# A change to a kernel

A Trainium2 kernel in Tile for eight cores. Each change is traced through the code before it is run; then its result is given, and at the end why.

## The inputs

From the reference program:

~~~python
kernel_name = 'mk_conv_seq_d1_conv_nchw256_40551f'
~~~

The reference program's inputs, by name, type and shape, before any split over the cores:

~~~text
x: bfloat16 [16, 256, 96, 96]
L0_conv_prototypes: bfloat16 [1, 16, 256]
L0_conv_pos_embed: bfloat16 [1, 256, 64, 64]
L0_conv_q_w: bfloat16 [256, 256]
L0_conv_q_b: bfloat16 [256]
L0_conv_k_w: bfloat16 [256, 256]
L0_conv_k_b: bfloat16 [256]
L0_conv_v_w: bfloat16 [256, 256]
L0_conv_v_b: bfloat16 [256]
L0_conv_out_w: bfloat16 [256, 256]
L0_conv_out_b: bfloat16 [256]
L0_conv_dw_w: bfloat16 [256, 1, 3, 3]
L0_conv_bn_g: bfloat16 [256]
L0_conv_bn_b: bfloat16 [256]
L0_conv_bn_mean: bfloat16 [256]
L0_conv_bn_var: bfloat16 [256]
L0_conv_gn_g: bfloat16 [256]
L0_conv_gn_b: bfloat16 [256]
~~~

## The kernel

This version passes the check below. Lines that stand in the diff are not repeated here, as marked.

~~~python
import numpy as np
import ml_dtypes
import concourse.bass as bass
from concourse import mybir
from concourse.expressions_rust import smax, smin
from concourse.libnrt import PhysicalAddress
from concourse.replica_groups import get_dma_mask_from_physical, logical_to_physical_core_id
BF = mybir.dt.bfloat16
F32 = mybir.dt.float32
ACT = mybir.ActivationFunctionType
ALU = mybir.AluOpType
AX = mybir.AxisListType
ET = mybir.EngineType
# ... lines 14 to 24 stand in the diff
    return {}
def _consts():
    ident = np.eye(128, dtype=np.float32)
    s0 = np.zeros((128, 98), np.float32)
    s1 = np.zeros((128, 98), np.float32)
    for w in range(96):
        s0[w, w + 1] = 1
        s1[w, w] = 1
    u6 = np.zeros((128, 96), np.float32)
    for w in range(96):
        k, r = divmod(w, 3)
        for j, v in {0: ((2 * k - 1, 1), (2 * k, 5)), 1: ((2 * k, 3), (2 * k + 1, 3)),
                     2: ((2 * k + 1, 5), (2 * k + 2, 1))}[r]:
            u6[min(max(j, 0), 63), w] += v
    e = np.zeros((128, 2, 256), np.float32)
    mo = np.zeros((128, 2), np.float32)
    for j in range(2):
        for r in range(4):
            dy = r - j
            for p in range(P):
                if 0 <= dy <= 2:
                    e[dy * 3 + 0, j, r * 16 + p] = 1
                    e[dy * 3 + 1, j, 64 + r * 16 + p] = 1
                    e[dy * 3 + 2, j, 128 + r * 16 + p] = 1
                if dy == 1:
                    mo[64 + r * 16 + p, j] = 1
    cb = np.concatenate([ident, s0, s1, u6, e.reshape(128, 512)], axis=1).astype(ml_dtypes.bfloat16)
    blk = np.kron(np.eye(4, dtype=np.float32), np.ones((32, 32), np.float32)) / (32.0 * HW)
    cf = np.concatenate([blk, mo], axis=1).astype(np.float32)
    m = np.ones((8, 14), np.float32)
    m[0, 0] = 0
    m[7, 13] = 0
    return cb, cf, m
def kernel(tc, ins, outs):
    nc = tc.nc
    out = outs[0]
    x = ins["x"]
    I = {k[len("L0_conv_"):]: v for k, v in ins.items() if k.startswith("L0_conv_")}
    cbn, cfn, mn = _consts()
    cb_d = nc.inline_tensor(cbn, name="cst_b")
    cf_d = nc.inline_tensor(cfn, name="cst_f")
    m_d = nc.inline_tensor(mn, name="cst_m")
    from contextlib import ExitStack
    with ExitStack() as es:
        sb = es.enter_context(tc.sbuf_pool(name="sb", bufs=1))
        wk = es.enter_context(tc.sbuf_pool(name="wk", bufs=2))
        pcv = es.enter_context(tc.psum_pool(name="pcv", bufs=2))
# ... lines 72 to 79 stand in the diff
        plm = sb.tile([96, SR * 16], BF, name="plm")
        PLB = sb.tile([96, 8, SR * 16], BF, name="PLB")
        cb = sb.tile([128, cbn.shape[1]], BF, name="cb")
# ... lines 83 to 142 stand in the diff
            t = wk.tile([128, n], F32, name="rt" + tag)
            nc.vector.tensor_scalar(out=y[:].bitcast(I32), in0=v.bitcast(I32), scalar1=1, scalar2=None, op0=ALU.arith_shift_right)
            nc.vector.tensor_scalar(out=y[:].bitcast(I32), in0=y[:].bitcast(I32), scalar1=-1.0, scalar2=float(0x5F3759DF), op0=ALU.mult, op1=ALU.add)
            for _ in range(3):
                nc.vector.tensor_tensor(out=t[:], in0=y[:], in1=y[:], op=ALU.mult)
                nc.vector.scalar_tensor_tensor(out=t[:], in0=t[:], scalar=-0.5, in1=v, op0=ALU.mult, op1=ALU.mult)
                nc.vector.scalar_tensor_tensor(out=y[:], in0=t[:], scalar=1.5, in1=y[:], op0=ALU.add, op1=ALU.mult)
            return y
        ones = sb.tile([1, 128], BF, name="ones")
        nc.vector.memset(ones[:], 1.0)
        kb_bc = sb.tile([128, 2, 16], BF, name="kb_bc")
        vb_bc = sb.tile([128, 2, 128], BF, name="vb_bc")
        for h in range(2):
            nc.vector.tensor_copy(out=kb_bc[:, h, :], in_=vc[:, 0, h:h + 1].broadcast_to([128, 16]))
            nc.vector.tensor_copy(out=vb_bc[:, h, :], in_=vc[:, 1, h:h + 1].broadcast_to([128, 128]))
        protT = sb.tile([128, 2, 16], BF, name="protT")
        for h in range(2):
# ... lines 160 to 166 stand in the diff
                nc.tensor.matmul(t[:], lhsT=kw[:, d, h * 128:(h + 1) * 128], rhs=qw[:, d, :], start=d == 0, stop=d == 1)
            nc.vector.tensor_copy(out=Msb[:, h, :], in_=t[:])
        AT = sb.tile([128, 2, 16], BF, name="AT")
        a0 = sb.tile([1, 16], BF, name="a0")
        for h in range(3):
            n, cs = (128, slice(h * 128, (h + 1) * 128)) if h < 2 else (1, slice(C, C + 1))
            t = pm.tile([128, 16], F32, name="pm")
            for d in range(2):
                nc.tensor.matmul(t[0:n, :], lhsT=Msb[:, d, cs], rhs=protT[:, d, :], start=d == 0, stop=False)
            for d in range(2):
                nc.tensor.matmul(t[0:n, :], lhsT=qw[:, d, cs], rhs=kb_bc[:, d, :], start=False, stop=d == 1)
            nc.vector.tensor_scalar(out=AT[:, h, :] if h < 2 else a0[:], in0=t[0:n, :], scalar1=SCALE, scalar2=None, op0=ALU.mult)
        t = pm.tile([64, 10, 16], F32, name="pm")
        for i in range(10):
            for h in range(2):
                nc.tensor.matmul(t[:, i, :], lhsT=posA[:, h, i, :], rhs=AT[:, h, :], start=h == 0, stop=False)
            nc.tensor.matmul(t[:, i, :], lhsT=ones[:, 0:64], rhs=a0[:], start=False, stop=True)
        GA = sb.tile([64, 160], BF, name="GA")
        nc.vector.tensor_copy(out=GA[:], in_=t[:].rearrange("p i q -> p (i q)"))
        t = pm.tile([96, 160], F32, name="pm")
        nc.tensor.matmul(t[:], lhsT=U6, rhs=GA[:], start=True, stop=True)
        t6 = sb.tile([96, 5, 2, 16], F32, name="t6")
        nc.vector.tensor_scalar(out=t6[:].rearrange("p a b q -> p (a b q)"), in0=t[:], scalar1=1.0 / 36, scalar2=None, op0=ALU.mult)
        t3 = sb.tile([96, 4, 16], F32, name="t3")
        nc.vector.tensor_scalar(out=t3[:], in0=t6[:, 1:5, 0, :], scalar1=3.0, scalar2=None, op0=ALU.mult)
        PLA = sb.tile([96, 15, 16], F32, name="PLA")
        plv = PLA[:].rearrange("p (k r) q -> p k r q", r=3)
        nc.vector.scalar_tensor_tensor(out=plv[:, :, 0, :], in0=t6[:, :, 0, :], scalar=5.0, in1=t6[:, :, 1, :], op0=ALU.mult, op1=ALU.add)
# ... lines 195 to 201 stand in the diff
                nc.tensor.transpose(t[:, c, :], ow[:, c, d * 128:(d + 1) * 128], ident)
            nc.scalar.copy(out=owT[:, d, :], in_=t[:].rearrange("p c q -> p (c q)"))
        M2 = sb.tile([128, 2, C], BF, name="M2")
        for h in range(2):
            t = pm.tile([128, C], F32, name="pm")
            for d in range(2):
                nc.tensor.matmul(t[:], lhsT=vw[:, d, h * 128:(h + 1) * 128], rhs=owT[:, d, :], start=d == 0, stop=d == 1)
            nc.scalar.copy(out=M2[:, h, :], in_=t[:])
        t = pm.tile([128, C], F32, name="pm")
        protR = sb.tile([128, 2, 8, 16], BF, name="protR")
        for h in range(2):
            nc.vector.tensor_copy(out=protR[:, h], in_=protT[:, h:h + 1, :].broadcast_to([128, 8, 16]))
        for d in range(2):
            nc.tensor.matmul(t[:], lhsT=protR[:, d].rearrange("p a q -> p (a q)"), rhs=M2[:, d, :], start=d == 0, stop=False)
        for d in range(2):
            nc.tensor.matmul(t[:], lhsT=vb_bc[:, d, :], rhs=owT[:, d, :], start=False, stop=False)
        nc.tensor.matmul(t[:], lhsT=ones[:], rhs=obr[:], start=False, stop=True)
        VR = sb.tile([128, C], F32, name="VR")
        nc.vector.tensor_copy(out=VR[:], in_=t[:])
        vf = sb.tile([128, len(names), 2], F32, name="vf")
        nc.vector.tensor_copy(out=vf[:], in_=vc[:])
        inv = sb.tile([128, 2], F32, name="inv")
        beta = sb.tile([128, 2], F32, name="beta")
        nc.vector.tensor_scalar(out=inv[:], in0=vf[:, 5, :], scalar1=EPS, scalar2=None, op0=ALU.add)
        nc.vector.tensor_tensor(out=inv[:], in0=rsqrt(inv[:], 2, "2")[:], in1=vf[:, 2, :], op=ALU.mult)
        nc.vector.tensor_tensor(out=beta[:], in0=inv[:], in1=vf[:, 4, :], op=ALU.mult)
        nc.vector.tensor_tensor(out=beta[:], in0=vf[:, 3, :], in1=beta[:], op=ALU.subtract)
        dws = sb.tile([128, 2, 9], BF, name="dws")
        dwT = sb.tile([9, C], BF, name="dwT")
        for h in range(2):
            nc.vector.tensor_scalar(out=dws[:, h, :], in0=dwr[:, h, :], scalar1=inv[:, h:h + 1], scalar2=None, op0=ALU.mult)
            t = pm.tile([9, 128], BF, name="pm")
            nc.tensor.transpose(t[:], dws[:, h, :], ident)
            nc.vector.tensor_copy(out=dwT[:, h * 128:(h + 1) * 128], in_=t[:])
        W1, W2, WO = [], [], []
        for j in range(2):
            w1 = sb.tile([128, C], BF, name=f"w1_{j}")
            w2_ = sb.tile([128, C], BF, name=f"w2_{j}")
            wo = sb.tile([128, C], BF, name=f"wo_{j}")
            t = pm.tile([128, 2, C], F32, name="pm")
            nc.tensor.matmul(t[:, 0, :], lhsT=E[j][:, 0:128], rhs=dwT[:], start=True, stop=True)
            nc.tensor.matmul(t[:, 1, :], lhsT=E[j][:, 128:256], rhs=dwT[:], start=True, stop=True)
            nc.vector.tensor_tensor(out=w1[:], in0=t[:, 0, :], in1=VR[:], op=ALU.mult)
            nc.vector.tensor_tensor(out=w2_[:], in0=t[:, 1, :], in1=VR[:], op=ALU.mult)
            nc.scalar.activation(out=wo[:], in_=VR[:], func=ACT.Copy, scale=mo[j])
            W1.append(w1)
            W2.append(w2_)
            WO.append(wo)
        def softmax(xt, rows, pl, attn_out, mask=None):
            n = len(rows)
            lg = pm.tile([96, n, 16], F32, name="pm")
            for r in range(n):
                for h in range(2):
                    nc.tensor.matmul(lg[:, r, :], lhsT=rows[r][h], rhs=AT[:, h, :], start=h == 0, stop=h == 1)
            L = wk.tile([96, 24, 16], F32, name="L")
            s = wk.tile([96, 24], F32, name="s")
            nc.vector.tensor_tensor(out=L[:, 0:n], in0=lg[:], in1=pl, op=ALU.add)
            nc.vector.tensor_reduce(out=s[:, 0:n], in_=L[:, 0:n], axis=AX.X, op=ALU.max)
            nc.vector.tensor_tensor(out=L[:, 0:n], in0=L[:, 0:n], in1=s[:, 0:n].unsqueeze(2).broadcast_to([96, n, 16]), op=ALU.subtract)
            nc.scalar.activation(out=L[:, 0:n], in_=L[:, 0:n], func=ACT.Exp)
            r_ = wk.tile([96, 24], F32, name="rr")
            nc.vector.tensor_reduce(out=r_[:, 0:n], in_=L[:, 0:n], axis=AX.X, op=ALU.add)
            nc.vector.reciprocal(out=r_[:, 0:n], in_=r_[:, 0:n])
            if mask is not None:
                nc.vector.tensor_tensor(out=r_[:, 0:n], in0=r_[:, 0:n], in1=mask, op=ALU.mult)
            nc.vector.tensor_tensor(out=attn_out, in0=L[:, 0:n], in1=r_[:, 0:n].unsqueeze(2).broadcast_to([96, n, 16]), op=ALU.mult)
        def im2col(attn, im, g0, ng):
            t = pm.tile([128, ng, 98], F32, name="pm")
            for g in range(ng):
                a = attn[:, 2 * (g0 + g):2 * (g0 + g) + 4, :].rearrange("p r q -> p (r q)")
                nc.tensor.matmul(t[0:64, g, :], lhsT=a, rhs=S0, start=True, stop=True)
                nc.tensor.matmul(t[64:128, g, :], lhsT=a, rhs=S1, start=True, stop=True)
            nc.scalar.copy(out=im[:, g0:g0 + ng, :], in_=t[:])
        def conv(im, h, xv, g0, ng, sums, si):
            hs = slice(h * 128, (h + 1) * 128)
            n = ng * W
            cv = pcv.tile([128, 2, 512], F32, name="cv")
            yps = []
            for j in range(2):
                yp = py.tile([128, 512], F32, name="yp")
                yps.append(yp)
                i0 = im[:, g0:g0 + ng, 0:96]
                nc.tensor.matmul(cv[:, j, 0:n], lhsT=W1[j][:, hs], rhs=i0, start=True, stop=False)
                nc.tensor.matmul(yp[:, 0:n], lhsT=ident, rhs=xv[:, g0:g0 + ng, j, :], start=True, stop=False)
                nc.tensor.matmul(cv[:, j, 0:n], lhsT=W2[j][:, hs], rhs=im[:, g0:g0 + ng, 2:98], start=False, stop=True)
                nc.tensor.matmul(yp[:, 0:n], lhsT=WO[j][:, hs], rhs=i0, start=False, stop=True)
            g = wk.tile([128, 2, 384], BF, name="g")
            nc.scalar.activation(out=g[:, :, 0:n], in_=cv[:, :, 0:n], func=ACT.Gelu, bias=beta[:, h:h + 1])
            for j in range(2):
                nc.vector.scalar_tensor_tensor(
                    out=xv[:, g0:g0 + ng, j, :], in0=yps[j][:, 0:n].rearrange("p (g w) -> p g w", w=W), scalar=1.0,
                    in1=g[:, j, 0:n].rearrange("p (g w) -> p g w", w=W), op0=ALU.mult, op1=ALU.add,
                    accum_out=sums[:, si + j:si + j + 1])
        def affine(mean, msq, hs, n, pool_pow):
            sc = wk.tile([128, 4, 2], F32, name="sc")
# ... lines 297 to 342 stand in the diff
                t = pm.tile([128, 4], F32, name="pm")
                nc.tensor.matmul(t[:], lhsT=blk, rhs=tot[:], start=True, stop=True)
                tv = t[:].rearrange("p (h k) -> p h k", k=2)
                sc = affine(tv[:, :, 0], tv[:, :, 1], slice(0, 2), 2, True)
# ... lines 347 to 442 stand in the diff
~~~

## The check

Each version is built for the chip and then run in the instruction-level simulator with its race detector on. The run must end, and the outputs must be finite and agree with the reference within bounds. A version can fail by a data race, a semaphore race, a deadlock, NaN or inf, wrong values, a read of memory that it has not written, or a refusal by the build. The simulator fills memory that was never written with NaN and refuses most reads of bytes that still belong to an earlier tile. Tile gives a tile its slot at its first write; tiles of one tag take their slots in the order in which the code first writes them, while other ready work may be reordered; a deadlock over slots is found when the kernel is built. The race detector takes semaphore waits and drains, with what follows from them, as order. Queue order serves between TensorE's matmuls and transposes, except in the row-tile case below; on another engine it does not order a compute instruction's write after an earlier compute instruction's read, whatever the distance. It also counts as data races, when nothing orders them, two engines on one PSUM bank and 32-partition quadrant, reads included; two matmuls from different row tiles of one tiling mode into one bank and quadrant; and two Pool instructions in which different Q7 cores both read or both write the same 16 partitions, the cores being counted from each operand's start partition. A wait on an engine's compute instruction covers its earlier compute instructions. Most reads of SBUF or PSUM bytes last written under another tensor's name are refused, padding included.

## Change 1, to the kernel above

~~~diff
--- before.py
+++ after.py
@@ -14,11 +14,13 @@
 NCORES = 8
 B, C, H, W, P = 16, 256, 96, 96, 16
 HW = H * W
-NA = 2
+AB = [1, 2, 3, 4, 5, 6, 7, 8, 0]
+NA = len(AB)
 SR = H // NCORES
 SP_ = SR * W
-NS = 8
+NSL = 4
 UQ = HW // 2
+DEPTH = 3
 EPS = 1e-5
 SCALE = C ** -0.5
 def input_shard_spec():
@@ -72,8 +74,8 @@
         py = es.enter_context(tc.psum_pool(name="py", bufs=2))
         pm = es.enter_context(tc.psum_pool(name="pm", bufs=2))
         pid = nc.sync.partition_id()
-        slots = [sb.tile([128, UQ], BF, name=f"slot{k}") for k in range(NS)]
-        xB = [sb.tile([128, 2, HW], BF, name=f"xB{j}") for j in range(2)]
+        slots = [sb.tile([128, HW], BF, name=f"slot{k}") for k in range(NSL)]
+        xB = sb.tile([128, 2, HW], BF, name="xB")
         xA = [sb.tile([128, 2, 14, W], BF, name=f"xA{b}") for b in range(NA)]
         stx = [sb.tile([128, 4], F32, name=f"stx{b}") for b in range(NA)]
         rst = [sb.tile([128, 8, 4], F32, name=f"rst{b}") for b in range(NA)]
@@ -83,60 +85,71 @@
         cf = sb.tile([128, cfn.shape[1]], F32, name="cf")
         mA = sb.tile([96, 14], F32, name="mA")
         prot = sb.tile([16, C], BF, name="prot")
-        kw = sb.tile([128, 2, C], BF, name="kw")
-        qw = sb.tile([128, 2, C + 1], BF, name="qw")
-        vw = sb.tile([128, 2, C], BF, name="vw")
-        ow = sb.tile([128, 2, C], BF, name="ow")
+        imB = sb.tile([128, 48, 98], BF, name="imB")
+        scratch, off = imB[:].rearrange("p a b -> p (a b)"), [0]
+        def carve(*shape):
+            n = int(np.prod(shape))
+            v = scratch[:, off[0]:off[0] + n]
+            off[0] += n + n % 2
+            if len(shape) == 2:
+                return v.rearrange("p (a b) -> p a b", b=shape[1])
+            return v.rearrange("p (a b c) -> p a b c", b=shape[1], c=shape[2])
+        kw, qw, vw, ow = carve(2, C), carve(2, C + 1), carve(2, C), carve(2, C)
+        posA = carve(2, 10, 64)
+        Msb, owT = carve(2, C + 1), carve(2, C)
         dwr = sb.tile([128, 2, 9], BF, name="dwr")
         obr = sb.tile([1, C], BF, name="obr")
-        posA = sb.tile([128, 2, 10, 64], BF, name="posA")
         names = ["k_b", "v_b", "bn_g", "bn_b", "bn_mean", "bn_var", "gn_g", "gn_b"]
         vc = sb.tile([128, len(names), 2], BF, name="vc")
         ident, S0, S1, U6 = cb[:, 0:128], cb[0:96, 128:226], cb[0:96, 226:324], cb[0:64, 324:420]
         E = [cb[0:9, 420 + 256 * j:676 + 256 * j] for j in range(2)]
         blk, mo = cf[:, 0:128], [cf[:, 128 + j:129 + j] for j in range(2)]
         xr = x.rearrange("b (h p) r w -> b p h r w", p=128)
+        xrow = x.rearrange("b c r w -> (b c r) w")
         posr = I["pos_embed"].rearrange("o (h p) i j -> (o p) h i j", p=128)
         w2 = lambda n: I[n].rearrange("(h p) e -> p h e", p=128)
         v2 = lambda n: I[n].rearrange("(h p) -> p h", p=128)
+        def load_strip(b):
+            if AB[b]:
+                src = xrow[bass.ds(pid * SR + (AB[b] * C * H - 1), C * H), :].rearrange("(h p r) w -> p h r w", p=128, r=H)
+                nc.sync.dma_start(out=xA[b][:], in_=src[:, :, 0:14, :])
+            else:
+                top = smax(pid * SR - 1, 0)
+                bot = smin(pid * SR + SR, H - 1)
+                nc.sync.dma_start(out=xA[b][:, :, 1:13, :], in_=xr[0][:, :, bass.ds(pid * SR, SR), :])
+                nc.sync.dma_start(out=xA[b][:, :, 0:1, :], in_=xr[0][:, :, bass.ds(top, 1), :])
+                nc.sync.dma_start(out=xA[b][:, :, 13:14, :], in_=xr[0][:, :, bass.ds(bot, 1), :])
+        nc.sync.dma_start(out=kw, in_=w2("k_w"))
         nc.sync.dma_start(out=prot[:], in_=I["prototypes"][0])
-        nc.sync.dma_start(out=kw[:], in_=w2("k_w"))
-        nc.sync.dma_start(out=qw[:, :, 0:C], in_=w2("q_w"))
+        nc.scalar.dma_start(out=qw[:, :, 0:C], in_=w2("q_w"))
         nc.scalar.dma_start(out=cb[:], in_=cb_d[:, :])
         with nc.allow_non_contiguous_dma("vectors"):
-            nc.gpsimd.dma_start(out=qw[:, :, C], in_=v2("q_b"))
-            for i, n in enumerate(names):
-                nc.gpsimd.dma_start(out=vc[:, i, :], in_=v2(n))
-            nc.gpsimd.dma_start(out=obr[:], in_=I["out_b"].rearrange("(o c) -> o c", o=1))
-            nc.scalar.dma_start(out=dwr[:], in_=I["dw_w"].rearrange("(h p) o a b -> p h (o a b)", p=128))
-        def load_strip(b):
-            top = smax(pid * SR - 1, 0)
-            bot = smin(pid * SR + SR, H - 1)
-            nc.sync.dma_start(out=xA[b][:, :, 1:13, :], in_=xr[b][:, :, bass.ds(pid * SR, SR), :])
-            nc.sync.dma_start(out=xA[b][:, :, 0:1, :], in_=xr[b][:, :, bass.ds(top, 1), :])
-            nc.sync.dma_start(out=xA[b][:, :, 13:14, :], in_=xr[b][:, :, bass.ds(bot, 1), :])
+            nc.scalar.dma_start(out=qw[:, :, C], in_=v2("q_b"))
+            nc.scalar.dma_start(out=vc[:, 0, :], in_=v2("k_b"))
         load_strip(0)
         nc.sync.dma_start(out=posA[:, :, 1:9, :], in_=posr[:, :, bass.ds(pid * 8, 8), :])
         nc.sync.dma_start(out=posA[:, :, 0:1, :], in_=posr[:, :, bass.ds(smax(pid * 8 - 1, 0), 1), :])
         nc.sync.dma_start(out=posA[:, :, 9:10, :], in_=posr[:, :, bass.ds(smin(pid * 8 + 8, 63), 1), :])
-        nc.scalar.dma_start(out=vw[:], in_=w2("v_w"))
-        nc.scalar.dma_start(out=ow[:], in_=w2("out_w"))
+        nc.sync.dma_start(out=mA[:], in_=m_d[bass.ds(pid, 1), :].broadcast_to([96, 14]))
+        nc.scalar.dma_start(out=vw, in_=w2("v_w"))
+        nc.scalar.dma_start(out=ow, in_=w2("out_w"))
+        with nc.allow_non_contiguous_dma("vectors"):
+            nc.scalar.dma_start(out=dwr[:], in_=I["dw_w"].rearrange("(h p) o a b -> p h (o a b)", p=128))
+            for i, n in enumerate(names):
+                if i:
+                    nc.scalar.dma_start(out=vc[:, i, :], in_=v2(n))
+            nc.scalar.dma_start(out=obr[:], in_=I["out_b"].rearrange("(o c) -> o c", o=1))
         nc.scalar.dma_start(out=cf[:], in_=cf_d[:, :])
-        nc.sync.dma_start(out=mA[:], in_=m_d[bass.ds(pid, 1), :].broadcast_to([96, 14]))
-        load_strip(1)
-        zc = sb.tile([128, 1], F32, name="zc")
+        for b in range(1, NA):
+            load_strip(b)
         mhalf = sb.tile([128, 2], F32, name="mhalf")
         nc.vector.memset(mhalf[:], -0.5)
-        nc.vector.memset(zc[:], 0.0)
-        nc.gpsimd.memset(xB[1][:, 0, :].bitcast(F32), 0.0)
-        nc.scalar.copy(out=xB[1][:, 1, :].bitcast(F32), in_=zc[:].broadcast_to([128, HW // 2]))
-        for j in range(2):
-            bid = pid + NA if j == 0 else smin(pid + (NA + 7), B - 1)
-            bsrc = xr.rearrange("b p h r w -> b p h (r w)")[bass.ds(bid, 1)]
-            kw_ = {} if j == 0 else dict(cond=pid > 0)
-            for q in range(4):
-                cs = slice(q * 24 * W, (q + 1) * 24 * W)
-                nc.sync.dma_start(out=xB[j][:, :, cs], in_=bsrc[:, :, :, cs].rearrange("o p h f -> (o p) h f"), **kw_)
+        for h in range(2):
+            nc.gpsimd.memset(xB[:, h, :].bitcast(F32), 0.0)
+        bsrc = xr.rearrange("b p h r w -> b p h (r w)")[bass.ds(pid + (NA - 1), 1)]
+        for q in range(4):
+            cs = slice(q * 24 * W, (q + 1) * 24 * W)
+            nc.sync.dma_start(out=xB[:, :, cs], in_=bsrc[:, :, :, cs].rearrange("o p h f -> (o p) h f"), cond=pid > 0)
         def rsqrt(v, n, tag):
             I32 = mybir.dt.int32
             y = wk.tile([128, n], F32, name="ry" + tag)
@@ -160,7 +173,6 @@
             t = pm.tile([128, 16], BF, name="pm")
             nc.tensor.transpose(t[:], prot[:, h * 128:(h + 1) * 128], ident[0:16, 0:16])
             nc.vector.tensor_copy(out=protT[:, h, :], in_=t[:])
-        Msb = sb.tile([128, 2, C + 1], BF, name="Msb")
         for h in range(2):
             t = pm.tile([128, C + 1], F32, name="pm")
             for d in range(2):
@@ -195,7 +207,6 @@
         nc.vector.scalar_tensor_tensor(out=plv[:, :, 1, :], in0=t6[:, :, 1, :], scalar=5.0, in1=t6[:, :, 0, :], op0=ALU.mult, op1=ALU.add)
         nc.vector.scalar_tensor_tensor(out=plv[:, 0:4, 2, :], in0=t6[:, 0:4, 1, :], scalar=3.0, in1=t3[:], op0=ALU.mult, op1=ALU.add)
         nc.vector.tensor_copy(out=plm[:], in_=PLA[:, 1:13, :].rearrange("p r q -> p (r q)"))
-        owT = sb.tile([128, 2, C], BF, name="owT")
         for d in range(2):
             t = pm.tile([128, 2, 128], BF, name="pm")
             for c in range(2):
@@ -297,46 +308,56 @@
             m, v, a, b_ = (sc[:, k, 0:n] for k in range(4))
             nc.vector.tensor_copy(out=m, in_=mean)
             nc.vector.tensor_tensor(out=v, in0=m, in1=m, op=ALU.mult)
-            nc.vector.tensor_tensor(out=v, in0=msq, in1=v, op=ALU.subtract)
-            nc.vector.tensor_scalar(out=v, in0=v, scalar1=0.0, scalar2=EPS, op0=ALU.max, op1=ALU.add)
+            nc.vector.scalar_tensor_tensor(out=v, in0=msq, scalar=EPS, in1=v, op0=ALU.add, op1=ALU.subtract)
             if pool_pow:
+                nc.gpsimd.tensor_scalar(out=v, in0=v, scalar1=EPS, scalar2=None, op0=ALU.max)
                 nc.gpsimd.tensor_tensor(out=a, in0=v, in1=mhalf[:, 0:n], op=ALU.pow)
                 r = a
             else:
+                nc.vector.tensor_scalar(out=v, in0=v, scalar1=EPS, scalar2=None, op0=ALU.max)
                 r = rsqrt(v, n, str(n))[:]
             nc.vector.tensor_tensor(out=a, in0=r, in1=vf[:, 6, hs], op=ALU.mult)
             nc.vector.tensor_tensor(out=b_, in0=m, in1=a, op=ALU.mult)
             nc.vector.tensor_tensor(out=b_, in0=vf[:, 7, hs], in1=b_, op=ALU.subtract)
             return sc
-        junk = sb.tile([128, 24 * W], BF, name="junk")
+        junk = sb.tile([128, SP_], BF, name="junk")
         yA = [xA[b][:, :, 1:13, :].rearrange("p h r w -> p h (r w)") for b in range(NA)]
-        nsem = 1 + NA + 2 * NS + 7 * 2 * NA
+        NU = 2 * NA
+        NSUB = 2 * NSL
         grp = [list(range(8))]
+        nsem = 1 + NA + 4 + NSL + NU + 2 * NSUB
         with tc.collective(replica_groups=grp, shared_outs=[PLB[:], *(r[:] for r in rst), *(s[:] for s in slots)], sems=nsem) as cc:
-            s_pl = cc.sems[0]
-            s_st = cc.sems[1:1 + NA]
-            s_slot = cc.sems[1 + NA:1 + NA + NS]
-            s_credit = cc.sems[1 + NA + NS:1 + NA + 2 * NS]
-            s_a = cc.sems[1 + NA + 2 * NS:]
+            it = iter(cc.sems)
+            take = lambda n: [next(it) for _ in range(n)]
+            s_pl, = take(1)
+            s_st, s_first, s_land, s_open = take(NA), take(4), take(NSL), take(NU)
+            s_sub, s_credit = take(NSUB), take(NSUB)
             inc = cc.remote_dma_broadcast_einops(PLB[:], plm[:], remote_sem=s_pl, repeat="R p f -> S p R f")
             cc.wait_inc(s_pl, inc, acquire=[PLB[:]])
-            attnA, imA, sumA = [], [], []
-            for b in range(NA):
-                at = sb.tile([96, 14, 16], BF, name=f"attnA{b}")
+            outr = out.rearrange("b (h p) r w -> b h p (r w)", p=128)
+            def route(arm, to):
+                src = arm.pa.phys
+                dst = logical_to_physical_core_id(arm.logical - arm.logical % 8 + to)
+                pa = PhysicalAddress.from_phys(dst, node_id=arm.node_id_4)
+                return dict(pid=pa.pnc, routing_id=pa.rid), get_dma_mask_from_physical(src % 128, dst)
+            def mask_from(arm, frm):
+                src = logical_to_physical_core_id(arm.logical - arm.logical % 8 + frm)
+                return get_dma_mask_from_physical(src, arm.pa.phys % 128)
+            def attend(b):
+                at = wk.tile([96, 14, 16], BF, name="attnA", bufs=3)
                 softmax(xA[b], [[xA[b][:, h, r, :] for h in range(2)] for r in range(14)], PLA[:, 0:14, :], at[:], mask=mA[:])
-                attnA.append(at)
-            for b in range(NA):
-                im = sb.tile([128, 6, 98], BF, name=f"imA{b}")
-                im2col(attnA[b], im, 0, 3)
-                im2col(attnA[b], im, 3, 3)
-                sums = sb.tile([128, 8], F32, name=f"sumA{b}")
-                for h in range(2):
-                    xv = xA[b][:, h, 1:13, :].rearrange("p (g j) w -> p g j w", j=2)
-                    for q in range(2):
-                        conv(im, h, xv, 3 * q, 3, sums, h * 4 + q * 2)
-                    nc.scalar.activation(out=junk[:, 0:SP_], in_=xA[b][:, h, 1:13, :].rearrange("p r w -> p (r w)"), func=ACT.Square,
-                                         accum_out=stx[b][:, 2 * h + 1:2 * h + 2])
-                    nc.vector.tensor_reduce(out=stx[b][:, 2 * h:2 * h + 1], in_=sums[:, 4 * h:4 * h + 4], axis=AX.X, op=ALU.add)
+                return at
+            def columns(at):
+                im = wk.tile([128, 6, 98], BF, name="imA")
+                im2col(at, im, 0, 3)
+                im2col(at, im, 3, 3)
+                return im
+            def strip_half(b, im, h, sums):
+                xv = xA[b][:, h, 1:13, :].rearrange("p (g j) w -> p g j w", j=2)
+                for q in range(2):
+                    conv(im, h, xv, 3 * q, 3, sums, h * 4 + q * 2)
+                nc.scalar.activation(out=junk[:], in_=yA[b][:, h, :], func=ACT.Square, accum_out=stx[b][:, 2 * h + 1:2 * h + 2])
+                nc.vector.tensor_reduce(out=stx[b][:, 2 * h:2 * h + 1], in_=sums[:, 4 * h:4 * h + 4], axis=AX.X, op=ALU.add)
             def finish_strip(b):
                 tot = wk.tile([128, 4], F32, name="tot")
                 nc.vector.tensor_reduce(out=tot[:], in_=rst[b][:].rearrange("p r k -> p k r"), axis=AX.X, op=ALU.add)
@@ -347,96 +368,115 @@
                 for h in range(2):
                     nc.vector.tensor_scalar(out=yA[b][:, h, :], in0=yA[b][:, h, :],
                                             scalar1=sc[:, 2, h:h + 1], scalar2=sc[:, 3, h:h + 1], op0=ALU.mult, op1=ALU.add)
-            outr = out.rearrange("b (h p) r w -> b h p (r w)", p=128)
-            def route(arm, to):
-                src = arm.pa.phys
-                dst = logical_to_physical_core_id(arm.logical - arm.logical % 8 + to)
-                pa = PhysicalAddress.from_phys(dst, node_id=arm.node_id_4)
-                return dict(pid=pa.pnc, routing_id=pa.rid), get_dma_mask_from_physical(src % 128, dst)
-            def mask_from(arm, frm):
-                src = logical_to_physical_core_id(arm.logical - arm.logical % 8 + frm)
-                return get_dma_mask_from_physical(src, arm.pa.phys % 128)
-            def landing(b, h, r):
-                return slots[(2 * b + h) * 2 + r // 4][:, (r % 4) * SP_:(r % 4 + 1) * SP_]
-            def arm_strip(arm, b):
+            def stats_send(b):
+                inc = cc.remote_dma_broadcast_einops(rst[b][:], stx[b][:], remote_sem=s_st[b], repeat="R p f -> S p R f")
+                cc.wait_inc(s_st[b], inc, acquire=[rst[b][:]])
+            strips = lambda u: slots[u % NSL][:, SP_:8 * SP_]
+            def open_slot(b):
+                return [(s_open[u], cc.remote_sem_update_broadcast(s_open[u], release=[strips(u)]).ins.remote_sem_inc())
+                        for u in (2 * b, 2 * b + 1)] if 2 * b >= NSL else [None, None]
+            def arrivals(arm):
+                return sum(mask_from(arm, r).bit_count() for r in range(1, 8))
+            def arm_strip(arm, b, opened, stores):
+                rank = arm.logical % 8
+                npc = 2 if b == 0 else 1
+                n = SP_ // npc
+                if rank:
+                    to, m = route(arm, 0)
+                for h in range(2):
+                    u = 2 * b + h
+                    land = slots[u % NSL][:, SP_:8 * SP_].rearrange("p (r f) -> p r f", r=7)
+                    if rank:
+                        if opened[h]:
+                            cc.wait_inc(*opened[h], block_collective=True)
+                        for k in range(npc):
+                            cc.remote_dma(land[:, rank - 1, k * n:(k + 1) * n], yA[b][:, h, k * n:(k + 1) * n],
+                                          remote_sem=s_first[2 * h + k] if b == 0 else s_land[u % NSL], dma_engine_mask=m, **to)
+                    else:
+                        o = outr[AB[b], h]
+                        store(stores, o[:, 0:SP_], yA[b][:, h, :])
+                        for k in range(npc):
+                            src = land[:, :, k * n:(k + 1) * n]
+                            cc.wait_inc(s_first[2 * h + k] if b == 0 else s_land[u % NSL], arrivals(arm), acquire=[src])
+                            store(stores, o[:, SP_:].rearrange("p (r f) -> p r f", r=7)[:, :, k * n:(k + 1) * n], src)
+            def store(stores, dst, src):
+                ins = nc.sync.dma_start(out=dst, in_=src)
+                if len(stores) >= DEPTH:
+                    tc.add_manual_dep(ins.ins, stores[-DEPTH].ins.name,
+                                      mybir.DependencyInfo(mybir.DependencyClass.Sync, mybir.DependencyReason.DATA),
+                                      reason="few stores queued, so that a slot's release is not behind them")
+                stores.append(ins)
+            units = [(h, s, q) for h in range(2) for s in (1, 4, 2, 6, 3, 5, 7) for q in range(2)]
+            def arm_units(arm, stores):
                 rank = arm.logical % 8
                 if rank:
                     to, m = route(arm, 0)
-                    for h in range(2):
-                        cc.remote_dma(landing(b, h, rank), yA[b][:, h, :],
-                                      remote_sem=s_a[(b * 2 + h) * 7 + rank - 1], dma_engine_mask=m, **to)
-                else:
-                    for h in range(2):
-                        for r in range(8):
-                            if r == 0:
-                                src = yA[b][:, h, :]
-                            else:
-                                src = landing(b, h, r)
-                                cc.wait_inc(s_a[(b * 2 + h) * 7 + r - 1], mask_from(arm, r).bit_count(), acquire=[src])
-                            nc.sync.dma_start(out=outr[b, h][:, r * SP_:(r + 1) * SP_], in_=src)
-            units = [(0, h, s, q) for h in range(2) for s in (0, 1, 4, 2, 6, 3, 5, 7) for q in range(2)]
-            units += [(1, h, s, q) for h in range(2) for s in (1, 4, 2, 6, 3, 5) for q in range(2)]
-            remote = [u for u in units if u[2]]
-            def arm_units(arm):
-                rank = arm.logical % 8
-                if rank:
-                    to, m = route(arm, 0)
-                    for v, (j, h, s, q) in enumerate(remote):
-                        if s != rank:
-                            continue
-                        cc.wait_inc(s_credit[v % NS], 1, block_collective=True)
-                        cc.remote_dma(slots[v % NS][:], xB[j][:, h, q * UQ:(q + 1) * UQ], remote_sem=s_slot[v % NS], dma_engine_mask=m, **to)
-                else:
-                    v = 0
-                    for j, h, s, q in units:
-                        src = xB[j][:, h, q * UQ:(q + 1) * UQ]
-                        if s:
-                            to, m = route(arm, s)
-                            src = slots[v % NS][:]
-                            cc.remote_sem_update(s_credit[v % NS], dma_engine_mask=m & -m, release=[src], **to)
-                            cc.wait_inc(s_slot[v % NS], mask_from(arm, s).bit_count(), acquire=[src])
-                            v += 1
-                        bid = s + (NA if j == 0 else NA + 7)
-                        nc.sync.dma_start(out=outr[bid, h][:, q * UQ:(q + 1) * UQ], in_=src)
-            def stats_send(b):
-                inc = cc.remote_dma_broadcast_einops(rst[b][:], stx[b][:], remote_sem=s_st[b], repeat="R p f -> S p R f")
-                cc.wait_inc(s_st[b], inc, acquire=[rst[b][:]])
-            stats_send(0)
-            finish_strip(0)
+                for v, (h, s, q) in enumerate(units):
+                    k = v % NSUB
+                    land = slots[k // 2][:, (k % 2) * UQ:(k % 2 + 1) * UQ]
+                    if rank == s:
+                        cc.wait_inc(s_credit[k], 1, block_collective=True)
+                        cc.remote_dma(land, xB[:, h, q * UQ:(q + 1) * UQ], remote_sem=s_sub[k], dma_engine_mask=m, **to)
+                    elif not rank:
+                        to, m = route(arm, s)
+                        cc.remote_sem_update(s_credit[k], dma_engine_mask=m & -m, release=[land], **to)
+                        cc.wait_inc(s_sub[k], mask_from(arm, s).bit_count(), acquire=[land])
+                        store(stores, outr[s + (NA - 1), h][:, q * UQ:(q + 1) * UQ], land)
+            def send_strip(b):
+                opened = open_slot(b)
+                for arm in tc.SwitchCoreId([ET.Pool, ET.SP]):
+                    arm_strip(arm, b, opened, [])
+            at = attend(0)
+            im = columns(at)
+            ats = {}
+            for b in range(NA):
+                sums = wk.tile([128, 8], F32, name="sumA")
+                strip_half(b, im, 0, sums)
+                strip_half(b, im, 1, sums)
+                stats_send(b)
+                if b == 0:
+                    ats.update({k: attend(k) for k in (1, 2)})
+                elif b == 2:
+                    ats.update({k: attend(k) for k in (3, 4, 5)})
+                elif b == 5:
+                    ats.update({k: attend(k) for k in (6, 7, 8)})
+                if b + 1 < NA:
+                    im = columns(ats[b + 1])
+                if b:
+                    finish_strip(b - 1)
+                if 1 <= b <= 5:
+                    send_strip(b - 1)
+            finish_strip(NA - 1)
+            at = sb.tile([96, 98, 16], BF, name="attnB")
+            nc.vector.memset(at[:, 0:1, :], 0.0)
+            nc.vector.memset(at[:, 97:98, :], 0.0)
+            pl = PLB[:].rearrange("p a (r q) -> p (a r) q", q=16)
+            for q in range(4):
+                rows = [[xB[:, h, r * W:(r + 1) * W] for h in range(2)] for r in range(24 * q, 24 * q + 24)]
+                softmax(xB, rows, pl[:, 24 * q:24 * q + 24, :], at[:, 1 + 24 * q:25 + 24 * q, :])
+            for g in range(12):
+                im2col(at, imB, 4 * g, 4)
+            for h in range(2):
+                sums = wk.tile([128, 24], F32, name="sums")
+                sq = wk.tile([128, 8], F32, name="sq")
+                st2 = wk.tile([128, 2], F32, name="st2")
+                xv = xB[:, h, :].rearrange("p (g j w) -> p g j w", j=2, w=W)
+                for g in range(12):
+                    conv(imB, h, xv, 4 * g, 4, sums, 2 * g)
+                    if g % 3 == 2:
+                        for q in range(g // 3 * 2, g // 3 * 2 + 2):
+                            nc.scalar.activation(out=junk[:], in_=xB[:, h, q * SP_:(q + 1) * SP_], func=ACT.Square,
+                                                 accum_out=sq[:, q:q + 1])
+                nc.vector.tensor_reduce(out=st2[:, 0:1], in_=sums[:], axis=AX.X, op=ALU.add)
+                nc.vector.tensor_reduce(out=st2[:, 1:2], in_=sq[:], axis=AX.X, op=ALU.add)
+                t = pm.tile([128, 2], F32, name="pm")
+                nc.tensor.matmul(t[:], lhsT=blk, rhs=st2[:], start=True, stop=True)
+                sc = affine(t[:, 0:1], t[:, 1:2], slice(h, h + 1), 1, True)
+                for q in range(2):
+                    cs = slice(q * UQ, (q + 1) * UQ)
+                    nc.vector.tensor_scalar(out=xB[:, h, cs], in0=xB[:, h, cs], scalar1=sc[:, 2, 0:1], scalar2=sc[:, 3, 0:1],
+                                            op0=ALU.mult, op1=ALU.add)
+            for b in range(5, NA):
+                send_strip(b)
             for arm in tc.SwitchCoreId([ET.Pool, ET.SP]):
-                arm_strip(arm, 0)
-            stats_send(1)
-            finish_strip(1)
-            for j in range(2):
-                at = sb.tile([96, 98, 16], BF, name="attnB")
-                nc.vector.memset(at[:, 0:1, :], 0.0)
-                nc.vector.memset(at[:, 97:98, :], 0.0)
-                im = sb.tile([128, 48, 98], BF, name="imB")
-                pl = PLB[:].rearrange("p a (r q) -> p (a r) q", q=16)
-                for q in range(4):
-                    rows = [[xB[j][:, h, r * W:(r + 1) * W] for h in range(2)] for r in range(24 * q, 24 * q + 24)]
-                    softmax(xB[j], rows, pl[:, 24 * q:24 * q + 24, :], at[:, 1 + 24 * q:25 + 24 * q, :])
-                for g in range(12):
-                    im2col(at, im, 4 * g, 4)
-                for h in range(2):
-                    sums = wk.tile([128, 24], F32, name="sums")
-                    sq = wk.tile([128, 4], F32, name="sq")
-                    st2 = wk.tile([128, 2], F32, name="st2")
-                    xv = xB[j][:, h, :].rearrange("p (g j w) -> p g j w", j=2, w=W)
-                    for q in range(4):
-                        for g in range(3):
-                            conv(im, h, xv, 4 * (3 * q + g), 4, sums, 2 * (3 * q + g))
-                        nc.scalar.activation(out=junk[:], in_=xB[j][:, h, q * 24 * W:(q + 1) * 24 * W], func=ACT.Square,
-                                             accum_out=sq[:, q:q + 1])
-                    nc.vector.tensor_reduce(out=st2[:, 0:1], in_=sums[:], axis=AX.X, op=ALU.add)
-                    nc.vector.tensor_reduce(out=st2[:, 1:2], in_=sq[:], axis=AX.X, op=ALU.add)
-                    t = pm.tile([128, 2], F32, name="pm")
-                    nc.tensor.matmul(t[:], lhsT=blk, rhs=st2[:], start=True, stop=True)
-                    sc = affine(t[:, 0:1], t[:, 1:2], slice(h, h + 1), 1, False)
-                    for q in range(2):
-                        cs = slice(q * UQ, (q + 1) * UQ)
-                        nc.vector.tensor_scalar(out=xB[j][:, h, cs], in0=xB[j][:, h, cs], scalar1=sc[:, 2, 0:1], scalar2=sc[:, 3, 0:1],
-                                                op0=ALU.mult, op1=ALU.add)
-            for arm in tc.SwitchCoreId([ET.Pool, ET.SP]):
-                arm_strip(arm, 1)
-                arm_units(arm)
+                arm_units(arm, [])
~~~

### Trace

1. Hunks in order.
 - Constants: `AB` has 9 entries, `NA`=9, `NSL`=4, `DEPTH`=3.
 - Tiles: 4 slots of [128, 9216] BF; one `xB`; 9 each of `xA`, `stx`, `rst`.
 - `imB` now comes early, with `kw, qw, vw, ow, posA, Msb, owT` carved from it.
 - `load_strip`: one row-shifted DMA where `AB[b]` is nonzero.
 - Vector loads move from `nc.gpsimd` to `nc.scalar`; `zc` goes; Pool clears both halves of `xB`.
 - `affine`: EPS is added before the subtraction, with a max on Pool or VectorE.
 - Semaphores: the split into `s_first`, `s_land`, `s_open`, `s_sub`, `s_credit`.
 - `attend`, `columns`, `strip_half`: rotating tags `attnA`, `imA`, `sumA`.
 - Strips go in nine `send_strip` calls; units move in 8 half-slots; stores carry manual edges.

2. Do the batches cover 0..15? Strips write `outr[AB[b], h]`, batches 1..8 and 0. Units write `outr[s + (NA - 1), h]`, s=1..7, giving 9..15. Core pid loads `pid + 8`. Every batch is written once.

3. Does the shifted load stay in bounds? Its start is `pid*12 + AB*24576 - 1`. For pid 0, AB=1 it is 24575; for pid 7, AB=8 it is 196691, ending at 221267 of 393216 rows. Row 0 at pid 0 and row 13 at pid 7 belong to a neighbouring channel, but are finite, and `m[0,0]` and `m[7,13]` zero their attention. Batch 0 keeps the clamped loads. Source and destination are both [128,2,14,96].

4. Does the carve fit, and are its bytes owned? 512+514+512+512+1280+514+512 = 4356 of 48*98 = 4704 elements, each start even. Both later `im2col(at, imB, ...)` writes and setup reads use the one tile `imB`, so Tile has the write-after-read dependency on setup matmuls. All 48 groups are rewritten (12 calls of 4) before the B convolution reads them.

5. Space per partition. Slots 73728, `xB` 36864, `xA` 9*5376=48384: 158976. Other early tiles with `imB` add about 17.8 KB, remaining `sb` tiles about 14.9 KB, `wk` about 10.7 KB. The total is near 202.4 KB. The Trainium skill's SBUF page gives about 208 KiB usable, 212992 bytes, so roughly 10 KB remains. PSUM is 2*2+2+2 = 8 banks, as before.

6. Can rotating tiles deadlock? `attnA` has 3 slots. Attention 0 is consumed before 1 and 2 are needed; `columns(2)` is traced at b=1, before 3,4,5 at b=2; `columns(5)` is traced at b=4, before 6,7,8 at b=5. At most three live. `imA` holds b and b+1 in two slots. Each `attend(k)` precedes `strip_half(k)`, which overwrites `xA[k]`, so it sees raw input.

7. `affine`: `scalar_tensor_tensor(out=v, in0=msq, scalar=EPS, in1=v, ...)` is (msq+EPS)-m². Only `msq` lies in PSUM, one PSUM input. The Pool max and pow touch `sc` and `mhalf` only, in SBUF. The base is at least EPS before pow, so no NaN even for rank 0's cleared `xB`. The Pool operations work on the same partitions, and Tile supplies waits between engines.

8. Semaphore count: `nsem` = 1+9+4+4+18+16 = 52. Takes: 1, then 9+4+4+18, then 8+8. They match.

9. Strip traffic, b=0: slots 0 and 1, `s_first[0..3]`, one per half strip; rank 0 waits for all seven senders' summed `arrivals` before each store. b=1: slots 2, 3 with `s_land[2]`, `s_land[3]`. b=2 (u=4,5) returns to slots 0, 1: is it gated? `open_slot(2)` broadcasts `s_open[4]`, `s_open[5]` with `release=[strips(u)]`, and senders do `cc.wait_inc(*opened[h], block_collective=True)`. Rank 0's release follows its stores from that slot, so no sender overwrites bytes being stored.

10. Could strip 3's increments satisfy strip 1's wait on `s_land[2]`? Strip 3's senders need rank 0's release of slot 2, which follows the store that followed the strip 1 wait. The increments are separated. The last trip, b=8 (u=16,17), uses slots 0, 1 after b=6 by the same chain.

11. `s_open` increments also reach rank 0, where no printed line waits on them. Does this make a semaphore race? Each `s_open[u]` is used for one u only, so no later wait can confuse them. A clear at the end of the collective would need order, but its lines are not printed; this remains the uncertain point.

12. Units: v=0..27, k=v%8. Rank 1 has v=0,1,14,15, so k=0,1,6,7; rank 4 has v=2,3,16,17, so k=2,3,0,1; rank 7 has v=12,13,26,27, so k=4,5,2,3. No rank receives a credit on one semaphore twice. On rank 0, unit 8 reuses k=0: its credit has `release=[land]`, after unit 0's wait and store. The first credits release halves of slots after strip stores of b=7 and b=8. Closed.

13. Does `add_manual_dep` deadlock? It ties `ins.ins` to the name of the store three back. With the newer store as dependent, it agrees with SP order; the reason string says few stores should be queued. Each call passes a fresh list, so no edge crosses arms or switches. Unit stores in one arm number 28, all chained backwards.

14. Cross-core waiting: all cores trace `stats_send(b)`, `finish_strip(b-1)`, `send_strip(b-1)` in one order. Rank 0's release at strip b needs only data of strip b-2, sent earlier. Ranks 1..7 have no local reader to hold their release. No cycle appears.

15. Arithmetic of B: `sums` columns 2g+j cover 0..23; `sq` pieces complete at g=2,5,8,11, covering 0..7, each after the conv rows it reads: at g=2, rows 0..23 equal 2304 elements. `junk` has 1152 columns, matching both uses. `vc` columns are all loaded, k_b first. The moved loads go into BF tiles without a cast, if the vectors share the dtype of `dw_w`, already loaded from ACT.

16. No fault stands. The riskiest access is the reuse of slots by strips b and b+2 from seven cores, closed by `release=[strips(u)]` with the `block_collective` wait; the unwaited `s_open` increments at rank 0 and the manual edge are the remaining doubt. The forecast is a pass.

Verdict before the run: it passes the check (chance of passing: 70 in 100).

### Result

The version failed with a semaphore race.

~~~text
concourse.bass_interp.WorkerRaceCondition: Worker process crashed during simulation: 1 (exit code 1)
Worker 1 raised bass_rust.SemaphoreRace: Pool (I-86515) clears semaphore 123:collective_22_88 from 32 to 0 but is not ordered after these increments of it, which may then land after it:
core 6 (I-4722) (incremented it to 2)
core 5 (I-4722) (incremented it to 4)
core 2 (I-4722) (incremented it to 6)
core 4 (I-4722) (incremented it to 8)
core 1 (I-4722) (incremented it to 10)
core 7 (I-4722) (incremented it to 12)
core 3 (I-4722) (incremented it to 14)
core 0 (I-4722) (incremented it to 16)
~~~

## Trying a fix

Step 11 found the place. 123:collective_22_88 is likely `cc.sems[22]`, which the takes 1, 9, 4, 4 make `s_open[4]`. The eight I-4722 increments of 2 reach 16. Rank 0's arm announces nothing, so the join likely pads 16 to the printed 32, and the final wait can pass on padding alone. Announce it there too.

~~~diff
--- before.py
+++ after.py
@@ -387,7 +387,7 @@
                     u = 2 * b + h
                     land = slots[u % NSL][:, SP_:8 * SP_].rearrange("p (r f) -> p r f", r=7)
+                    if opened[h]:
+                        cc.wait_inc(*opened[h], block_collective=True)
                     if rank:
-                        if opened[h]:
-                            cc.wait_inc(*opened[h], block_collective=True)
                         for k in range(npc):
                             cc.remote_dma(land[:, rank - 1, k * n:(k + 1) * n], yA[b][:, h, k * n:(k + 1) * n],
~~~

Every arm now announces the same `s_open` count and waits for it on Pool, so rank 0 needs no padding and its clear follows all eight increments. The new risk is a cycle: rank 0's Pool waits for its own release, which needs only the stores of strip b-2, traced earlier. No count or space changes. The other semaphores get remote increments only where an arm announces them. A second fault among units or stores may still be hidden. Chance of passing: 79 in 100.

The patched version passed the check.

The run bears out that announcing `s_open` in rank 0's arm too ends the report. The patch touches no other semaphore, which agrees with reading the 22 in the printed name as `s_open[4]`. The patched version was not run on a chip. The patch cures the fault, but rank 0's later sends and signals now wait for all eight. The forecast's "needs only the stores of strip b-2" is false: the wait needs seven peers' signals too. "only where an arm announces them" is false: `s_pl` and `s_st` are announced outside arms.

## Why change 1 failed

Deciding rule, from the message: a clear of a collective semaphore must be ordered after every earlier increment of it. Arms may announce different totals, and the join pads the lower ones up to the largest. Rank 0's arm announced nothing, so it was padded by 16, and the eight increments of 2 bring its total to the printed 32. A total made up by padding at the join does not supply that order, since the padding alone can meet a wait for 16; a wait that needs every remote increment does.

Before the change the only semaphores of `cc.sems` raised by a broadcast to all cores were `s_pl` and `s_st`, and each was announced outside the arms on every core. The credits went from rank 0 to one core, whose own arm waited for them.

The seven senders already waited before writing, so the data was gated. No printed line shows a late increment on hardware. On a chip no harm is shown: only the checker objects.

The trace in hindsight. Step 11 came to the place. It noted that the `s_open` increments reach rank 0, "where no printed line waits on them", and that a clear "would need order". It then set "Each `s_open[u]` is used for one u only" against the doubt and left the clear open because its lines are not printed. Single use rules out another `u`'s wait being met by these increments. It does not order the clear after the increments, and the check lists a semaphore race among its failures. Step 16 listed it as remaining doubt and still forecast a pass. The contrast was printed: `stats_send` announces its wait straight after its broadcast, on every core, while `open_slot` returns the count and leaves the wait to an arm under `if rank:`. The patched version keeps the wait in the arm but takes it out from under that test.

Smaller slips: step 13 says 28 stores are "all chained backwards", but `len(stores) >= DEPTH` gives edges to 25 and none to the first three. Step 9 says that rank 0 waits for the arrivals "before each store", but the store of its own part, from `yA[b][:, h, :]`, comes before the waits of that half `h`.

To carry over. When a broadcast increments a semaphore on all cores, check that each core announces the full count, either outside the rank-dependent arms or in every one of them. Every announced count is waited for at the end of the kernel, so the clear is then ordered after the increments, and `block_collective=True` is not needed for that; a semaphore used only once is not thereby safe.
